# A change to a kernel

A Trainium2 kernel in raw Bass. Each change is traced through the code before it is run; then its result is given, and at the end why.

## The inputs

From the reference program:

~~~python
kernel_name = 'mk_adaln_attn_ffn_d1_seqx_r4_05c4d5'
~~~

The reference program's inputs, by name, type and shape:

~~~text
x: float32 [2, 1024, 256]
cond_1024: float32 [2, 256]
L0_cond_gate_w: float32 [768, 4]
L0_cond_gate_b: float32 [4]
L0_cond_time_w: float32 [256, 8]
L0_cond_time_b: float32 [8]
L0_cond_ew1: float32 [4, 256, 1024]
L0_cond_eb1: float32 [4, 1024]
L0_cond_ew2: float32 [4, 1024, 256]
L0_cond_eb2: float32 [4, 256]
L0_cond_sw1: float32 [256, 1024]
L0_cond_sb1: float32 [1024]
L0_cond_sw2: float32 [1024, 256]
L0_cond_sb2: float32 [256]
L0_attn_w_qkv: float32 [768, 256]
L0_attn_w_proj: float32 [256, 256]
L0_cond2_conv_b: float32 [256]
L0_cond2_Wp: float32 [256, 128]
L0_cond2_bp: float32 [128]
L0_cond2_Ws: float32 [256, 64]
L0_cond2_bs: float32 [64]
L0_cond2_A_log: float32 [64]
L0_cond2_dt_log: float32 [64]
L0_cond2_Wo: float32 [64, 256]
L0_cond2_bo: float32 [256]
L0_ffn_Wr: float32 [256, 8]
L0_ffn_br: float32 [8]
L0_ffn_W1: float32 [8, 256, 1024]
L0_ffn_W2: float32 [8, 1024, 256]
~~~

## The kernel

This version passes the check below. Parts that the changes do not touch are left out, as marked.

~~~python
from contextlib import ExitStack
import concourse.bass as bass
from concourse import mybir
F32 = mybir.dt.float32
F32R = mybir.dt.float32r
BF16 = mybir.dt.bfloat16
I32 = mybir.dt.int32
ALU = mybir.AluOpType
ACT = mybir.ActivationFunctionType
AX = mybir.AxisListType.X
P = 128
NB, L, C = 2, 1024, 256
CK = C // P
T = NB * L
LT = L // P
TT = T // P
# ... lines 17 to 26 left out
N = 64
RE = 8
NO_TOKEN = 2.0 * T
TILES = (T - RE) // P + RE
TW = TILES + TILES % 2
L3 = L // 3
REGION = [(0, L3), (L3, 2 * L3), (2 * L3, L)]
# ... lines 34 to 40 left out
def layer_kernel(nc, a, out):
    with ExitStack() as ctx:
        def sem(name):
            return ctx.enter_context(nc.semaphore(name))
        base = -(-nc.sbuf_base // 64) * 64
        ARENA = 204 * 1024
        ctx.enter_context(nc.sbuf_tensor("arena", [P, ARENA // 4], F32))
        cursor = [base]
        def sb(name, shape, dt, at=None):
            size = 1
            for s in shape[1:]:
                size *= s
            size *= 2 if dt == BF16 else 4
            if at is None:
                at = cursor
            off = at[0]
            at[0] = off + -(-size // 32) * 32
            assert at[0] <= base + ARENA, (name, at[0] - base - ARENA)
            return nc.alloc_sbuf_tensor_at(name, shape, dt, offset=off)
        ident = sb("ident", [P, P], F32)
        split_at = cursor[0]
        x_tm = sb("x_tm", [P, TT, C], F32)
        v_tm = sb("v_tm", [P, TT, C], F32)
        w_hi = sb("w_hi", [P, 4, CK * 512], F32R, [split_at])
        w_lo = sb("w_lo", [P, 4, CK * 512], F32R, [split_at + 16384])
# ... lines 66 to 69 left out
        gate_bias = sb("gate_bias", [NB, NE], F32)
        time_bias = sb("time_bias", [NB, 2 * NE], F32)
        eb2_col = sb("eb2_col", [P, CK, NE], F32)
        sb2_col = sb("sb2_col", [P, CK], F32)
        b1_col = sb("b1_col", [P, STEPS * FC], F32)
        convb_col = sb("convb_col", [P, CK], F32)
        bp_b = sb("bp_b", [P, 1], F32)
        bp_c = sb("bp_c", [P, 1], F32)
# ... lines 78 to 85 stand in the diff
        ones = sb("ones", [P, P], F32)
        iota_e = sb("iota_e", [P, RE], F32)
        iota_tok = sb("iota_tok", [P, TT], F32)
        token1 = sb("token1", [P, TT], F32)
        iota_start = sb("iota_start", [P, TW + 1], F32)
        iota_lane = sb("iota_lane", [P, P], F32)
        iota_tile = sb("iota_tile", [P, TILES], F32)
        pick_row = sb("pick_row", [NB, NB, P], F32)
# ... lines 94 to 105 left out
        route = sb("route", [P, TT, RE], F32)
# ... lines 107 to 112 left out
        stage = cursor[0]
        at = [stage]
        qk_tm = [sb(f"qk_tm{b}", [P, LT, 2 * C], F32, at) for b in range(NB)]
        x_at, x_hi, x_lo = [], [], []
        for b in range(NB):
            x_at.append(at[0])
            x_hi.append(sb(f"x_hi{b}", [P, CK, L], F32R, at))
            x_lo.append(sb(f"x_lo{b}", [P, CK, L], F32R, at))
# ... lines 121 to 131 left out
        y_hi = sb("y_hi", [P, CK, L], F32R, at)
        y_lo = sb("y_lo", [P, CK, L], F32R, at)
# ... lines 134 to 136 left out
        qkv_raw = sb("qkv_raw", [P, 3 * CK, C], F32, [stage])
        proj_raw = sb("proj_raw", [P, CK, C], F32, [stage + 8192])
        at = [x_at[0]]
        parts = [sb(f"parts_{i}", [P, 3, L], BF16, at) for i in range(2)]
        rest = sb("rest", [P, 2, 512], F32, at)
        assert at[0] <= x_at[1]
        at = [y_at]
        square = [sb(f"square_{i}", [P, 2, 3 * C], F32, at) for i in range(2)]
        ssum = sb("ssum", [P, LT, 3 * H], F32, at)
        assert at[0] <= wq_at
        pexp = [sb("pexp_0", [P, HG, L], F32, [stage]), sb("pexp_1", [P, HG, L], F32, [x_at[1]])]
        at = [after_x]
        q_stack, k_stack = [], []
        for i in range(2):
            q_stack.append(sb(f"q_stack_{i}", [TERMS * D, HG, L], BF16, at))
            k_stack.append(sb(f"k_stack_{i}", [TERMS * D, HG, L], BF16, at))
        v_ones = [sb(f"v_ones_{i}", [P, LT, HG, VW], F32, at) for i in range(2)]
        yT = sb("yT", [P, L], F32, at)
        y_tm = sb("y_tm", [P, LT, HG, D], F32, at)
        y_dot = sb("y_dot", [P, LT, HG, D], F32, at)
        assert at[0] <= y_at
        at = [wq_at]
        y_r = sb("y_r", [P, LT, HG], F32, at)
        y_d = sb("y_d", [P, LT, HG], F32, at)
        ctx_tm = sb("ctx_tm", [P, TT, C], F32, at)
        ctxT = [sb(f"ctxT_{i}", [P, 2, CK, P], F32, at) for i in range(2)]
        after_b = at[0]
        WE = 16384
        top = base + ARENA - RE * WE
        w_all = sb("w_all", [P, RE, CK * FF + FC * C], F32, [top])
        spare = (base + ARENA - after_b) // WE
# ... lines 168 to 179 stand in the diff
        re = [sb(f"re_{i}", [P, RE], F32, at) for i in range(4)]
        tl = sb("tl", [P, TILES, RE], F32, at)
        tf = sb("tf", [P, TILES], F32, at)
        sl = sb("sl", [P, TT], F32, at)
        past = sb("past", [P, TT, TW + 1], F32, at)
        in_tile = sb("in_tile", [P, TT, TW], F32, at)
        tile_of = sb("tile_of", [P, TT], F32, at)
        lane = sb("lane", [P, TT], F32, at)
        tile_hot = sb("tile_hot", [P, TT, 3, TW], F32R, at)
        prob_hi = sb("prob_hi", [P, TT], F32R, at)
# ... lines 190 to 197 stand in the diff
        xsT_hi = [sb(f"xsT_hi{i}", [P, CK, P], F32R, at) for i in range(2)]
        xsT_lo = [sb(f"xsT_lo{i}", [P, CK, P], F32R, at) for i in range(2)]
        fh = [sb(f"fh_{i}", [P, FF], F32, at) for i in range(2)]
        fhT_hi = sb("fhT_hi", [P, FC, P], F32R, at)
        fhT_lo = sb("fhT_lo", [P, FC, P], F32R, at)
        fo = [sb(f"fo_{i}", [P, C], F32, at) for i in range(2)]
        assert at[0] <= top
        psum = ctx.enter_context(nc.psum_tensor("psum", [P, 8, 512], F32))
        def bank(i):
# ... lines 207 to 212 stand in the diff
        out_rows = out.rearrange("b l c -> (b l) c")
        x_in = [sem(f"x_in{b}") for b in range(NB)]
        const_in = sem("const_in")
        wproj_in = sem("wproj_in")
# ... lines 217 to 223 stand in the diff
        hi_out = sem("hi_out")
        lo_out = sem("lo_out")
        gate_in_made = sem("gate_in_made")
        gate_logits = sem("gate_logits")
        gate_exp = sem("gate_exp")
        gate_step = sem("gate_step")
        gate_rows_made = sem("gate_rows_made")
        gate_wide = sem("gate_wide")
# ... lines 232 to 274 left out
        ctxT_out = sem("ctxT_out")
# ... lines 276 to 279 left out
        conv_done = sem("conv_done")
        seq_made = sem("seq_made")
        seq_step = sem("seq_step")
        decay_step = sem("decay_step")
        decay_e = sem("decay_e")
        neg_abs = sem("neg_abs")
        soft_log = sem("soft_log")
# ... lines 287 to 295 stand in the diff
        route_done = sem("route_done")
        onehot_done = sem("onehot_done")
        ranks_made = sem("ranks_made")
        rstep = sem("rstep")
        slots_done = sem("slots_done")
        lanes_made = sem("lanes_made")
        tokens_made = sem("tokens_made")
        tokens_known = sem("tokens_known")
        x3_stored = sem("x3_stored")
        expert_in = [sem(f"expert_in{e}") for e in range(RE)]
# ... lines 306 to 324 left out
        def wide(ap, axis, n):
            v = ap.unsqueeze(axis)
            shape = list(v.shape)
            shape[axis] = n
            return v.to_broadcast(shape)
        def after(eng, s, value):
            if not isinstance(value, int) or value > 0:
                eng.wait_ge(s, value)
        CONSTS = 6
        col = lambda ap: ap.rearrange("(k p) -> p k", p=P)
        half = [slice(N * b, N * b + N) for b in range(NB)]
        one = lambda ap: ap.rearrange("(n a) -> n a", a=1)
        late_consts = [(convb_col[:], col(a["conv_b"])), (bo_col[:], col(a["bo"])),
# ... lines 338 to 346 stand in the diff
        def quarter(e, q):
            if q < 2:
                w = w_all[:, bass.ds(e, 1), 0:CK * FF].rearrange("p e (k h n) -> p (e k) h n", k=CK, h=2)
                return w[:, :, q, :]
            a0 = CK * FF + (q - 2) * 1024
            return w_all[:, bass.ds(e, 1), a0:a0 + 1024].rearrange("p e (k n) -> p (e k) n", k=CK)
        def split_quarter(w, q):
            return w[:, q, :].rearrange("p (k n) -> p k n", k=CK)
        def steps(eng, step):
            for s in range(-2, RE - 2):
                step(s, s % 2, s // 2)
            with eng.Fori((RE - 2) // 2, (TILES - 3) // 2) as m:
# ... lines 359 to 364 left out
        def place_of_expert(eng, s):
            if is_tile(s):
                return eng.value_load(tile_i[0:1, bass.ds(s, 1)], min_val=0, max_val=RE - 1)
# ... lines 368 to 379 left out
        def _(sp):
            for b in range(NB):
                sp.dma_start(x_tm[:, b * LT:(b + 1) * LT, :],
                             a["x"][b].rearrange("(i p) c -> p i c", p=P)).then_inc(x_in[b], 16)
            sp.dma_start(qkv_raw[:], a["w_qkv"].rearrange("(r p) c -> p r c", p=P)).then_inc(wproj_in, 16)
            sp.dma_start(proj_raw[:], a["w_proj"].rearrange("(r p) c -> p r c", p=P)).then_inc(wproj_in, 16)
            chosen = {}
            def load_pair(s, i, k):
                n = 4 * s + 2 * i + k
                after(sp, w_split, 2 * n - 2)
# ... lines 390 to 396 left out
                sp.dma_start(raw1[k][:], w1.rearrange("(k p) f -> p k f", p=P)[:, :, bass.ds(f0, 2 * P)])\
                    .then_inc(raw_in[k], 16)
                sp.dma_start(raw2[k][:], w2.rearrange("(f p) c -> p f c", p=P)[:, bass.ds(f0 // P, 2), :])\
                    .then_inc(raw_in[k], 16)
            def store_parts(b, k):
                u = 4 * b + k
                sp.wait_ge(part3, 2 * u + 2 if b == 0 else 8 + k + 1)
                sp.dma_start(parts_d[b, k].rearrange("s p n -> p s n"), parts[u % 2][:])\
                    .then_inc(parts_out[u % 2], 16)
            sp.dma_start(b1_col[:, 0:FC], col(a["sb1"]),
                         allow_slow_non_contiguous=True).then_inc(b1_in, 16)
            for dst, src in ((eb2_col[:, 0, :], a["eb2"][:, 0:P].rearrange("e p -> p e")),
                             (eb2_col[:, 1, :], a["eb2"][:, P:C].rearrange("e p -> p e")),
                             (sb2_col[:], col(a["sb2"]))):
# ... lines 411 to 417 stand in the diff
                    for s1 in range(1, STEPS):
                        src = a["sb1"]
                        if s1 % 3:
                            b, k = s1 // 3, s1 % 3 - 1
                            chosen[s1] = sp.value_load(expert_i[0:1, b, k:k + 1], min_val=0, max_val=NE - 1)
                            src = a["eb1"][bass.ds(chosen[s1], 1), :].rearrange("e f -> (e f)")
                        sp.dma_start(b1_col[:, s1 * FC:(s1 + 1) * FC], col(src),
# ... lines 425 to 431 left out
            def load_stacks(g):
# ... lines 433 to 435 left out
                if g >= 2:
                    sp.wait_ge(scored, HG * LT * (g - 1))
                for kk, (stack, order) in enumerate(((q_stack, Q_PART), (k_stack, K_PART))):
                    if g < 2 or hg % 2 == 0:
                        u = 4 * b + cq + 2 * kk
                        sp.wait_ge(parts_out[u % 2], 16 * (u // 2 + 1))
                    for t, s in enumerate(order):
                        sp.dma_start(stack[g % 2][D * t:D * t + D, :, :],
                                     parts_d[b, cq + 2 * kk, s, r, :].rearrange("(j d) n -> d j n", j=HG))\
                            .then_inc(stack_in[g % 2], 16)
            def load_expert(e):
                at_e = w_all[:, RE - 1 - e, :]
                sp.dma_start(at_e[:, 0:CK * FF].rearrange("p (k f) -> p k f", k=CK),
                             a["W1"][e].rearrange("(k p) f -> p k f", p=P)).then_inc(expert_in[e], 16)
                sp.dma_start(at_e[:, CK * FF:].rearrange("p (f c) -> p f c", f=FC),
                             a["W2"][e].rearrange("(f p) c -> p f c", p=P)).then_inc(expert_in[e], 16)
            sp.wait_ge(unit_done, 2 * FC * STEPS)
# ... lines 453 to 459 left out
                    for e in range(spare):
                        load_expert(e)
            for b in range(NB):
                sp.wait_ge(x2_done, (b + 1) * LT // 2)
                sp.dma_start(x2_d[b * L:(b + 1) * L, :].rearrange("(i p) c -> p i c", p=P),
                             x_tm[:, b * LT:(b + 1) * LT, :]).then_inc(x2_stored, 16)
            sp.wait_ge(proj_made, TT // 2)
# ... lines 467 to 476 stand in the diff
            sp.wait_ge(x2s_in[0], 16)
            for e in range(RE - under_route, RE):
                load_expert(e)
            sp.wait_ge(x2_stored, 16 * NB)
            for i in range(2):
                sp.wait_ge(out_stored[i], 16 * ((TILES + 1 - i) // 2))
        @block.gpsimd
        def _(pool):
            steps = [0]
            def link(ins):
                steps[0] += 1
                ins.then_inc(pool_step, 1)
                pool.wait_ge(pool_step, steps[0])
# ... lines 490 to 496 stand in the diff
            pool.affine_select(out=tri[:], in_=tri[:], compare_op=ALU.is_gt, fill=0.0, base=0,
                               pattern=[[1, P]], channel_multiplier=-1)
            pool.affine_select(out=pick_row[:], in_=pick_row[:], compare_op=ALU.not_equal, fill=1.0, base=0,
                               pattern=[[-1, NB], [0, P]], channel_multiplier=1)
            pool.iota(iota_e[:], pattern=[[1, RE]], base=0, channel_multiplier=0,
                      allow_small_or_imprecise_dtypes=True)
            pool.iota(iota_tok[:], pattern=[[P, TT]], base=0, channel_multiplier=0,
                      allow_small_or_imprecise_dtypes=True)
            pool.iota(iota_start[:], pattern=[[P, TW + 1]], base=0, channel_multiplier=0,
# ... lines 506 to 512 left out
            def split_quad(q):
                for k in range(4):
# ... lines 515 to 518 left out
                    after(pool, unit_done, 2 * u - 6)
# ... lines 520 to 536 left out
            for g in range(GROUPS):
# ... lines 538 to 541 left out
                    pool.wait_ge(v_base, 3 + g)
                pool.tensor_copy(v_ones[g % 2][:, :, :, 0:D],
                                 v_tm[:, b * LT:(b + 1) * LT, hg * HG * D:(hg + 1) * HG * D]
                                 .rearrange("p i (j d) -> p i j d", j=HG)).then_inc(v_ready, 1)
                if g == 1:
                    for n in range(LT // 2):
                        after(pool, summed, 4 + n - 1)
                        q2, v2 = qk_tm[1][:, 2 * n:2 * n + 2, :], v_tm[:, LT + 2 * n:LT + 2 * n + 2, :]
# ... lines 550 to 563 stand in the diff
                                        bounds_check=T - 1, oob_is_err=False).then_inc(done, 16)
            def load_x3(s):
                after(pool, xs_turned, s - 1)
                gather(xs[s % 2][:], x3_d, s, xs_in[s % 2])
            def load_x2(s):
                after(pool, fo_out, s - 1)
                gather(x2s[s % 2][:], x2_d, s, x2s_in[s % 2])
            load_x3(0)
# ... lines 572 to 574 left out
            for s in range(TILES):
# ... lines 576 to 580 left out
                pool.indirect_dma_start(out=out_rows,
                                        out_offset=bass.IndirectOffsetOnAxis(ap=token_s[:, s:s + 1], axis=0),
                                        in_=fo[s % 2][:], in_offset=None,
                                        bounds_check=T - 1, oob_is_err=False).then_inc(out_stored[s % 2], 16)
        @block.scalar
        def _(act):
            for dst, src in ((cond_col[:, 0, :], a["cond"][:, 0:P].rearrange("b p -> p b")),
# ... lines 588 to 590 left out
                             (gate_bias[:], a["gate_b"].partition_broadcast(NB)),
                             (time_bias[:], a["time_b"].partition_broadcast(NB))):
                act.dma_start(dst, src, allow_slow_non_contiguous=True).then_inc(const_in, 16)
            def hi_parts(m):
# ... lines 595 to 603 left out
                act.copy(dst, src).then_inc(hi_out, 1)
# ... lines 605 to 612 left out
            def gelu_quad(q, between=None, turns_from=None):
                for k in range(8):
# ... lines 615 to 618 left out
                    after(act, h_split, v - 3)
                    act.sem_inc(act_passed, 1)
                    act.activation(hid[k % 4][:], bank(k % 4), ACT.Gelu_apprx_tanh,
                                   bias=b1_col[:, bass.ds(4 * q + k // 2, 1)]).then_inc(gelu_done, 1)
# ... lines 623 to 626 left out
            def qkv_to_sbuf(b):
                for i in range(LT):
                    act.wait_ge(qkv_made, b * LT + i + 1)
                    act.copy(qk_tm[b][:, i, :], bank(2 * i % 4))
                    act.copy(v_tm[:, b * LT + i, :], bank((2 * i + 1) % 4)[:, 0:C]).then_inc(qkv_out, 1)
            def y_out(b):
# ... lines 633 to 635 left out
                after(act, normed, 4 * b)
                for n in range(4):
                    t, c = n // 2, n % 2
                    for x0, x1, r in CUTS[t]:
                        ins = act.activation(y_hi[:, c, 512 * t + x0:512 * t + x1], bank(4 + n)[:, x0:x1],
                                             ACT.Identity, bias=bias_col[:, c, b, r:r + 1])
# ... lines 642 to 650 left out
            def squares(n):
                act.wait_ge(qkv_out, 2 * n + 2)
                after(act, summed, n - 1)
# ... lines 654 to 656 left out
            def first_part(w):
                act.wait_ge(turned, w + 1)
                after(act, parts_out[w // 2 % 2], 16 * (w // 4))
                act.copy(parts[w // 2 % 2][:, 0, 512 * (w % 2):512 * (w % 2) + 512], bank(0 if w % 2 else 2))\
                    .then_inc(part1, 1)
            def second_part(w):
                act.wait_ge(rest1, w + 1)
                act.copy(parts[w // 2 % 2][:, 1, 512 * (w % 2):512 * (w % 2) + 512], rest[:, w % 2, :])\
# ... lines 665 to 678 left out
            def exps(g):
                for u in range(HG * LT):
# ... lines 681 to 683 left out
                    if j == 0:
                        after(act, av_done, LT * g + mt - 1)
# ... lines 686 to 696 left out
            act.wait_ge(late_in, 16 * LATE)
            def ctx_to_sbuf(w):
                act.wait_ge(ctx_turned, w + 1)
                after(act, proj_made, w - 1)
                act.copy(ctxT[w % 2][:].rearrange("p i k n -> p (i k n)"), bank(w % 2))\
                    .then_inc(ctxT_out, 1)
            def x2_to_sbuf(w):
                c, s = w % 2, slice(512 * (w // 2), 512 * (w // 2) + 512)
                act.wait_ge(x2_turned, w + 1)
                act.activation(convT[:, c, s], x2_bank(w), ACT.Identity, bias=convb_col[:, c:c + 1],
                               scale=cond_col[:, c, 1:2])
                act.copy(x2T[:, c, s], x2_bank(w)).then_inc(x2T_out, 1)
            for w in range(4):
                ctx_to_sbuf(w)
            for w in range(4):
                x2_to_sbuf(w)
            for w in range(4, 7):
                ctx_to_sbuf(w)
# ... lines 715 to 722 stand in the diff
                act.activation(gate_e[:, c], gate_e[:, c], ACT.Exp).then_inc(soft_exp, 1)
            act.wait_ge(decay_e, 1)
            act.activation(decay[:, 2:4], decay[:, 2:4], ACT.Ln, bias=1.0).then_inc(decay_e, 1)
            for n in range(2):
                c = slice(512 * n, 512 * n + 512)
                act.wait_ge(soft_exp, n + 1)
                act.activation(gate_e[:, c], gate_e[:, c], ACT.Ln, bias=1.0).then_inc(soft_log, 1)
            for n in range(2):
# ... lines 731 to 747 stand in the diff
                if is_tile(s + 1):
                    act.wait_ge(w1_used, 2 * s + 4)
                    after(act, fh_turned, s)
                    act.activation(fh[1 - i][:].rearrange("p (h n) -> p h n", h=2),
                                   psum[:, 2 * (1 - i):2 * (1 - i) + 2, :], ACT.Gelu).then_inc(fh_out, 1)
                if is_tile(s + 2):
                    if not isinstance(s, int) or s != -2:
                        x_hi_part(s + 2, i)
                    if isinstance(s, int) and s + 2 < RE:
                        act.wait_ge(expert_in[s + 2], 32)
                    for h in range(2):
                        after(act, w1_used, 2 * s + 3 + h)
                        act.sem_inc(act_passed, 1)
                        act.copy(split_quarter(w_hi, h), quarter(e2, h)).then_inc(w1_hi, 1)
                    if isinstance(s, int) and s == -2:
                        x_hi_part(0, 0)
                if is_tile(s + 1):
                    for q in range(2):
                        after(act, w2_used, 2 * s + 1 + q)
                        act.sem_inc(act_passed, 1)
                        act.copy(split_quarter(w_hi, 2 + q), quarter(e1, 2 + q)).then_inc(w2_hi, 1)
                        if q == 0:
                            act.wait_ge(fh_turned, s + 2)
                            after(act, w2_used, 2 * s + 2)
                            for h in range(2):
                                act.copy(fhT_hi[:, 4 * h:4 * h + 4, :].rearrange("p f n -> p (f n)"), bank(4 + h))\
                                    .then_inc(fhT_hi_out, 1)
            def x_hi_part(s, i):
                act.wait_ge(xs_turned, s + 1)
# ... lines 777 to 783 stand in the diff
        @block.vector
        def _(dve):
            def chain(s):
                n = [0]
                def link(ins):
                    n[0] += 1
                    ins.then_inc(s, 1)
                    dve.wait_ge(s, n[0])
# ... lines 792 to 823 left out
            link(dve.tensor_scalar(gate_in[:, 0], gate_in[:, 0], 1.0 / L, None, ALU.mult))
            dve.tensor_scalar(gate_in[:, 1:3], gate_in[:, 1:3], 1.0 / (L - L3), None, ALU.mult)\
# ... lines 826 to 862 left out
            def split_quad(q, between=None, turns_from=None):
                for k in range(8):
# ... lines 865 to 868 left out
                    after(dve, unit_done, v - 3)
# ... lines 870 to 901 left out
            link(dve.tensor_tensor(eb2w[:], wide(eb2_col[:], 2, NB), wide(picked[:, :, 4:8], 1, CK), ALU.mult))
            of = [eb2w[:, :, :, e] for e in range(NE)]
            bias = [bias_col[:, :, :, r] for r in range(3)]
            link(dve.tensor_tensor(bias[2], of[0], of[3], ALU.add))
            link(dve.tensor_tensor(bias[0], bias[2], of[1], ALU.add))
            link(dve.tensor_tensor(bias[1], bias[2], of[2], ALU.add))
            link(dve.tensor_tensor(bias[2], bias[0], of[2], ALU.add))
            for b in range(NB):
                ins = dve.tensor_tensor(bias_col[:, :, b, :], bias_col[:, :, b, :], wide(sb2_col[:], 2, 3), ALU.add)
# ... lines 911 to 914 left out
            dve.wait_ge(late_in, 16 * LATE)
# ... lines 916 to 919 left out
            def sum_squares(b, n):
                dve.wait_ge(squared[b], n + 1)
                after(dve, normed, 4 * b)
# ... lines 923 to 931 left out
            def norm(b, n):
# ... lines 933 to 936 left out
                dve.tensor_tensor(qk, qk, wide(ssum[:, 2 * n:2 * n + 2, 0:2 * H], 3, D), ALU.mult)\
                    .then_inc(normed, 1)
            def take_rest(w):
                dve.wait_ge(part1, w + 1)
                after(dve, part3, w - 1)
# ... lines 942 to 980 left out
            def take_output(g):
                dve.wait_ge(av_done, LT * (g + 1))
                after(dve, y_turned, g)
                dve.tensor_copy(yT[:].rearrange("p (h n) -> p h n", h=2), psum[:, 6:8, :]).then_inc(yT_out, 1)
            def finish_group(b, hg):
                g = (H // HG) * b + hg
                after(dve, ctx_done, g)
# ... lines 988 to 993 left out
                dve.tensor_tensor(y_tm[:], y[:, :, :, 0:D], wide(y_r[:], 3, D), ALU.mult).then_inc(y_read, 1)
# ... lines 995 to 1002 left out
                dve.tensor_tensor(y_dot[:], v, wide(y_d[:], 3, D), ALU.mult).then_inc(post_step, 1)
# ... lines 1004 to 1023 left out
            dve.wait_ge(late_in, 16 * LATE)
# ... lines 1025 to 1029 left out
            def past_tap(b):
                dve.wait_ge(x2T_out, 4 * b + 4)
                for c in range(CK):
                    s = slice(b * L + 1, (b + 1) * L)
                    ins = stt(convT[:, c, s], x2T[:, c, b * L:(b + 1) * L - 1], cond_col[:, c, 0:1],
                              convT[:, c, s], ALU.mult, ALU.add)
                ins.then_inc(conv_done, 1)
            take_output(GROUPS - 1)
            for w in range(3):
                add_x(w)
            finish_group(1, H // HG - 1)
            add_x(3)
            past_tap(0)
# ... lines 1043 to 1048 stand in the diff
                dve.wait_ge(seq_made, n + 1)
                link(dve.tensor_scalar(seq_u[:, c], bank(2 + n), bs_col[:, 0:1], None, ALU.add))
            for n in range(2):
                c = slice(512 * n, 512 * n + 512)
                dve.wait_ge(seq_made, n + 3)
                link(dve.tensor_scalar(gate_b[:, c], bank(n), bp_b[:, 0:1], None, ALU.add))
                stt(gate_e[:, c], gate_b[:, c], -1.0, gate_b[:, c], ALU.mult, ALU.min).then_inc(neg_abs, 1)
            dve.wait_ge(decay_e, 2)
# ... lines 1057 to 1059 left out
            for n in range(2):
                c = slice(512 * n, 512 * n + 512)
                dve.wait_ge(soft_log, n + 1)
                link(stt(gate_b[:, c], gate_b[:, c], 0.0, gate_e[:, c], ALU.max, ALU.add))
                link(stt(gate_b[:, c], gate_b[:, c], decay[:, 5:6], seq_u[:, c], ALU.mult, ALU.mult))
                link(dve.tensor_tensor_scan(gate_e[:, c], decay[:, 6:7].to_broadcast([P, 512]), gate_b[:, c],
                                            gate_e[:, 511:512] if n else 0.0, ALU.mult, ALU.add))
                dve.wait_ge(tanh_done, n + 1)
                dve.tensor_tensor(seq_u[:, c], gate_e[:, c], gate_c[:, c], ALU.mult).then_inc(state_out, 1)
# ... lines 1069 to 1075 stand in the diff
            link(stt(rt[1][:], rt[0][:], -float(RE), wide(iota_e[:], 1, TT), ALU.mult, ALU.add))
            link(dve.tensor_reduce(sl[:], rt[1][:], AX, ALU.min))
            stt(onehot[:], wide(iota_e[:], 1, TT), -float(RE), wide(sl[:], 2, RE), ALU.add, ALU.is_equal)\
                .then_inc(onehot_done, 1)
            link(dve.tensor_copy(prob_hi[:], prob[:]))
            link(dve.tensor_tensor(prob_lo[:], prob[:], prob_hi[:].bitcast(F32), ALU.subtract))
            dve.wait_ge(ranks_made, 1)
            within = bank(0)[:, 0:TT * RE].rearrange("p (i e) -> p i e", e=RE)
            link(dve.tensor_copy(rt[3][:].rearrange("p i e -> p (i e)"), bank(1)[:, 0:TT * RE]))
# ... lines 1085 to 1093 left out
            link(dve.tensor_tensor(rk[0][:], wide(running[:, TT - 1, :], 2, TT), wide(iota_tok[:], 1, RE),
# ... lines 1095 to 1097 left out
            link(dve.tensor_tensor_scan(re[2][:], ones[:, 0:RE], re[1][:], 0.0, ALU.mult, ALU.add))
            link(dve.tensor_tensor(re[3][:], re[2][:], re[1][:], ALU.subtract))
            link(stt(rt[8][:], wide(re[3][:], 1, TT), float(P), rt[1][:], ALU.mult, ALU.add))
            link(dve.tensor_tensor(rt[0][:], rt[8][:], onehot[:], ALU.mult))
            link(dve.tensor_reduce(sl[:], rt[0][:], AX, ALU.add))
            link(dve.tensor_tensor(past[:], wide(sl[:], 2, TW + 1), wide(iota_start[:], 1, TT), ALU.is_ge))
            dve.tensor_reduce(tile_of[:], past[:, :, 1:TW], AX, ALU.add)
            link(dve.tensor_tensor(in_tile[:], past[:, :, 0:TW], past[:, :, 1:], ALU.subtract))
            link(stt(lane[:], tile_of[:], -float(P), sl[:], ALU.mult, ALU.add))
            dve.tensor_tensor(tile_hot[:, :, 0, :], in_tile[:], wide(token1[:], 2, TW), ALU.mult)
            dve.tensor_tensor(tile_hot[:, :, 1, :], in_tile[:], wide(prob_hi[:].bitcast(F32), 2, TW), ALU.mult)
            dve.tensor_tensor(tile_hot[:, :, 2, :], in_tile[:], wide(prob_lo[:], 2, TW), ALU.mult)
            for n in range(2):
                i8 = slice(8 * n, 8 * n + 8)
                dve.tensor_tensor(lane_hot[:, i8, :], wide(lane[:, i8], 2, P), wide(iota_lane[:], 1, 8),
                                  ALU.is_equal).then_inc(lanes_made, 1)
            link(dve.tensor_tensor(tl[:], wide(iota_tile[:], 2, RE), wide(re[2][:], 1, TILES), ALU.is_ge))
            link(dve.tensor_reduce(tf[:], tl[:], AX, ALU.add))
            link(dve.tensor_scalar(tf[:], tf[:], float(RE - 1), None, ALU.min))
            dve.tensor_scalar(tile_i[:], tf[:], -1.0, float(RE - 1), ALU.mult, ALU.add).then_inc(slots_done, 1)
# ... lines 1118 to 1121 left out
            link(dve.tensor_copy(prob_s[:], bank(2)[:, 2 * TW:2 * TW + TILES]))
            link(dve.tensor_tensor(prob_s[:], bank(2)[:, TW:TW + TILES], prob_s[:], ALU.add))
# ... lines 1124 to 1150 left out
            def x_lo_part(s, i):
                dve.wait_ge(x_hi_out, s + 1)
                dve.tensor_tensor(xsT_lo[i][:].rearrange("p k n -> p (k n)"), bank(6)[:, 0:C],
                                  xsT_hi[i][:].rearrange("p k n -> p (k n)").bitcast(F32), ALU.subtract)\
                    .then_inc(x_lo_out, 1)
            def o_tile(s, i, m):
                dve.wait_ge(w2_used, 2 * s + 2)
                dve.wait_ge(x2s_in[i], 16 * m + 16)
# ... lines 1159 to 1165 stand in the diff
        def _(pe):
            pe.wait_ge(consts_made, 1)
            for m in range(12):
                if m == 0 or m == 4:
                    pe.wait_ge(x_in[m // 4], 16)
                if m == 8:
                    pe.wait_ge(wproj_in, 32)
                if m >= 8:
                    pe.wait_ge(lo_out, m - 6)
                for n in range(4):
# ... lines 1176 to 1183 left out
                    ins = pe.transpose(bank(m if m < 8 else m - 7)[:, n * P:(n + 1) * P], src, ident[:])
# ... lines 1185 to 1198 left out
            def up(b, v, k):
# ... lines 1200 to 1202 left out
                after(pe, gelu_done, v - 3)
# ... lines 1204 to 1230 left out
            def turn_qk(w, q, k):
                pe.wait_ge(normed, 4)
                pe.wait_ge(gelu_done, 8 * q + k - 1)
                for n in range(4):
                    ins = pe.transpose(bank((k + 2) % 4)[:, n * P:(n + 1) * P],
                                       qk_tm[0][:, 4 * (w % 2) + n, (w // 2) * P:(w // 2 + 1) * P], ident[:])
# ... lines 1237 to 1281 left out
            def turn(g, r):
                pe.wait_ge(yT_out, g + 1)
                for i in range(LT):
                    ins = pe.transpose(psum[:, 2 * r + i // 4, (i % 4) * P:(i % 4 + 1) * P],
                                       yT[:, i * P:(i + 1) * P], ident[:])
                ins.then_inc(y_turned, 1)
            def turn_b(k, r):
                pe.wait_ge(normed, 8)
                for i in range(LT):
                    ins = pe.transpose(psum[:, 2 * r + i // 4, (i % 4) * P:(i % 4 + 1) * P],
                                       qk_tm[1][:, i, k * P:(k + 1) * P], ident[:])
# ... lines 1293 to 1318 left out
            def values(g, i, mt, h):
                if h == 0:
                    pe.wait_ge(exp_done, PER * g + HG * (mt + 1))
                    if mt == 0:
                        pe.wait_ge(v_ready, g + 1)
                        after(pe, yT_out, g)
# ... lines 1325 to 1358 left out
            def turn_ctx(w):
                pe.wait_ge(ctx_done, 4 if w < 4 else 8)
                after(pe, ctxT_out, w - 1)
                for n in range(4):
                    ins = pe.transpose(bank(w % 2)[:, n * P:(n + 1) * P],
                                       ctx_tm[:, 2 * w + n // 2, (n % 2) * P:(n % 2 + 1) * P], ident[:])
# ... lines 1365 to 1367 left out
            def project(w):
                pe.wait_ge(ctxT_out, w + 1)
                after(pe, x2_done, w - 1)
# ... lines 1371 to 1375 left out
            def turn_x2(w):
# ... lines 1377 to 1379 left out
                after(pe, x2T_out, w - 3)
                for n in range(4):
                    ins = pe.transpose(x2_bank(w)[:, n * P:(n + 1) * P],
                                       x_tm[:, 4 * (w // 2) + n, (w % 2) * P:(w % 2 + 1) * P], ident[:])
# ... lines 1384 to 1390 left out
            for w in range(4):
                turn_x2(w)
            turn_ctx(4)
            for w in range(4, TT // 2):
                if w + 1 < TT // 2:
                    turn_ctx(w + 1)
                project(w)
# ... lines 1398 to 1405 stand in the diff
                              start=(k == 0), stop=(k == n - 1))
            pe.wait_ge(late_in, 16 * LATE)
            pe.wait_ge(x2T_out, TT // 2)
# ... lines 1409 to 1414 stand in the diff
                            s = slice(b * L + 512 * n, b * L + 512 * n + 512)
                            ins = pe.matmul(psum[half[b], 2 * k + n, :], w[:, c, :], src[:, c, s],
# ... lines 1417 to 1452 stand in the diff
                    pe.wait_ge(lanes_made, i // 8 + 1)
                ins = pe.matmul(bank(2)[:, 0:3 * TW], lane_hot[:, i, :],
                                tile_hot[:, i].rearrange("p a s -> p (a s)"), start=(i == 0), stop=(i == TT - 1))
            ins.then_inc(tokens_made, 1)
            def turn_x(s, i, n):
                pe.wait_ge(xs_in[i], 16 * n)
                after(pe, x_lo_out, s)
                for c in range(CK):
                    ins = pe.transpose(bank(6)[:, c * P:(c + 1) * P], xs[i][:, c * P:(c + 1) * P], ident[:])
                ins.then_inc(xs_turned, 1)
            def expert_up(s, i):
                pe.wait_ge(x_lo_out, s + 1)
                after(pe, fh_out, s - 1)
# ... lines 1466 to 1472 left out
            def turn_h(s, i):
                pe.wait_ge(fh_out, s + 1)
                after(pe, fhT_lo_out, 2 * s)
                for f in range(FC):
                    ins = pe.transpose(psum[:, 4 + f // 4, (f % 4) * P:(f % 4 + 1) * P],
                                       fh[i][:, f * P:(f + 1) * P], ident[:])
                ins.then_inc(fh_turned, 1)
            def expert_down(s, i):
                after(pe, fo_out, s)
# ... lines 1482 to 1507 left out
_INS = {"x": "x", "cond": "cond_1024", "gate_w": "L0_cond_gate_w", "gate_b": "L0_cond_gate_b",
# ... lines 1509 to 1511 left out
        "conv_b": "L0_cond2_conv_b", "Wp": "L0_cond2_Wp", "bp": "L0_cond2_bp", "Ws": "L0_cond2_Ws",
        "bs": "L0_cond2_bs", "A_log": "L0_cond2_A_log", "dt_log": "L0_cond2_dt_log", "Wo": "L0_cond2_Wo",
        "bo": "L0_cond2_bo", "Wr": "L0_ffn_Wr", "br": "L0_ffn_br", "W1": "L0_ffn_W1", "W2": "L0_ffn_W2"}
def kernel(**inputs):
# ... lines 1516 to 1525 left out
    out = nc.dram_tensor("out_0", (NB, L, C), F32, kind="ExternalOutput").ap()
# ... lines 1527 to 1529 left out
~~~

## The check

Each version is built for the chip and then run in the instruction-level simulator with its race detector on. The run must end, and the outputs must be finite and agree with the reference within bounds. A version can fail by a data race, a semaphore race, a deadlock, NaN or inf, wrong values, a read of memory that it has not written, or a refusal by the build. The simulator fills memory that was never written with NaN and refuses most reads of bytes that still belong to an earlier tile. The race detector takes semaphore waits and drains, with what follows from them, as order. Queue order serves between TensorE's matmuls and transposes, except in the row-tile case below; on another engine it does not order a compute instruction's write after an earlier compute instruction's read, whatever the distance. It also counts as data races, when nothing orders them, two engines on one PSUM bank and 32-partition quadrant, reads included; two matmuls from different row tiles of one tiling mode into one bank and quadrant; and two Pool instructions in which different Q7 cores both read or both write the same 16 partitions, the cores being counted from each operand's start partition. A wait on an engine's compute instruction covers its earlier compute instructions. Most reads of SBUF or PSUM bytes last written under another tensor's name are refused, padding included.

## Change 1, to the kernel above

~~~diff
--- before.py
+++ after.py
@@ -78,8 +78,13 @@
         bs_col = sb("bs_col", [P, 1], F32)
         wp_sb = sb("wp_sb", [P, CK, 2 * N], F32)
         ws_sb = sb("ws_sb", [P, CK, N], F32)
-        wo_sb = sb("wo_sb", [P, NB, C], F32)
+        wo_sb = sb("wo_sb", [P, C], F32)
         bo_col = sb("bo_col", [P, CK], F32)
+        bo_wide = sb("bo_wide", [P, CK, P], F32)
+        bo_row = sb("bo_row", [P, 2, C], F32)
+        woT = sb("woT", [P, CK, P], F32)
+        wowr = sb("wowr", [P, NB, RE], F32)
+        blr_row = sb("blr_row", [P, RE], F32)
         wr_sb = sb("wr_sb", [P, CK, RE], F32)
         br_row = sb("br_row", [P, RE], F32)
         tri = sb("tri", [P, P], F32)
@@ -168,12 +173,15 @@
         at = [stage]
         x2T = sb("x2T", [P, CK, T], F32, at)
         convT = sb("convT", [P, CK, T], F32, at)
+        lane_hot = sb("lane_hot", [P, TT, P], F32R, at)
+        under_route = -(-(at[0] - top) // WE)
+        at = [split_at + 16384]
         gate_b = sb("gate_b", [P, L], F32, at)
         gate_e = sb("gate_e", [P, L], F32, at)
         seq_u = sb("seq_u", [P, L], F32, at)
         gate_c = sb("gate_c", [P, L], F32, at)
-        x3T = sb("x3T", [P, CK, T], F32, [stage])
-        x3_tm = sb("x3_tm", [P, TT, C], F32, [stage + 16384])
+        x3_tm = sb("x3_tm", [P, TT, C], F32, [stage])
+        at = [stage + 16384]
         rt = [sb(f"rt_{i}", [P, TT, RE], F32, at) for i in range(9)]
         onehot = rt[2]
         rk = [sb(f"rk_{i}", [P, RE, TT], F32, at) for i in range(2)]
@@ -190,8 +198,7 @@
         prob_lo = sb("prob_lo", [P, TT], F32, at)
         no_token = sb("no_token", [P, TILES], F32, at)
         token_f = sb("token_f", [P, TILES], F32, at)
-        lane_hot = sb("lane_hot", [P, TT, P], F32R, [stage + 32768])
-        under_route = -(-(at[0] - top) // WE)
+        assert at[0] <= stage + 32768
         at = [stage]
         xs = [sb(f"xs_{i}", [P, C], F32, at) for i in range(2)]
         x2s = [sb(f"x2s_{i}", [P, C], F32, at) for i in range(2)]
@@ -207,6 +214,8 @@
             return psum[:, i, :]
         def x2_bank(w):
             return bank((2, 3, 6, 7)[w % 4])
+        def x3_bank(w):
+            return (0, 1, 2, 3, 4, 5, 0, 1)[w]
         parts_d = nc.dram_tensor("parts_d", [NB, 4, 3, P, L], BF16).ap()
         x3_d = nc.dram_tensor("x3_d", [T, C], F32).ap()
         x2_d = nc.dram_tensor("x2_d", [T, C], F32).ap()
@@ -217,7 +226,6 @@
         b1_in = sem("b1_in")
         bias_in = sem("bias_in")
         late_in = sem("late_in")
-        wo_base = sem("wo_base")
         consts_made = sem("consts_made")
         pool_step = sem("pool_step")
         setup_filled = sem("setup_filled")
@@ -287,9 +295,13 @@
         soft_exp = sem("soft_exp")
         tanh_done = sem("tanh_done")
         state_out = sem("state_out")
-        x3T_made = sem("x3T_made")
-        x3T_out = sem("x3T_out")
-        x3_turned = sem("x3_turned")
+        wo_turned = sem("wo_turned")
+        wo_out = sem("wo_out")
+        wowr_made = sem("wowr_made")
+        wowr_out = sem("wowr_out")
+        bo_base = sem("bo_base")
+        bo_spread = sem("bo_spread")
+        x3_made = sem("x3_made")
         x3_out = sem("x3_out")
         logits_made = sem("logits_made")
         logits_out = sem("logits_out")
@@ -338,9 +350,11 @@
                        (wp_sb[:], a["Wp"].rearrange("(k p) n -> p k n", p=P)),
                        (ws_sb[:], a["Ws"].rearrange("(k p) n -> p k n", p=P)),
                        (wr_sb[:], a["Wr"].rearrange("(k p) e -> p k e", p=P)),
-                       (br_row[:], a["br"].partition_broadcast(P))]
+                       (br_row[:], a["br"].partition_broadcast(P)),
+                       (bo_row[0:1, 0, :], a["bo"].rearrange("(a n) -> a n", a=1)),
+                       (bo_row[0:1, 1, :], a["bo"].rearrange("(a n) -> a n", a=1))]
         for b in range(NB):
-            late_consts += [(wo_sb[half[b], b, :], a["Wo"]), (bp_b[half[b], :], one(a["bp"][0:N])),
+            late_consts += [(wo_sb[half[b], :], a["Wo"]), (bp_b[half[b], :], one(a["bp"][0:N])),
                             (bp_c[half[b], :], one(a["bp"][N:2 * N])), (bs_col[half[b], :], one(a["bs"])),
                             (decay[half[b], 0:1], one(a["A_log"])), (decay[half[b], 1:2], one(a["dt_log"]))]
         LATE = len(late_consts)
@@ -411,7 +425,7 @@
                 sp.dma_start(dst, src, allow_slow_non_contiguous=True).then_inc(bias_in, 16)
             for s in range(STEPS):
                 if s == 1:
-                    sp.wait_ge(wo_base, 1)
+                    sp.wait_ge(bo_base, 1)
                     for dst, src in late_consts:
                         sp.dma_start(dst, src, allow_slow_non_contiguous=True).then_inc(late_in, 16)
                     sp.wait_ge(experts_known, 1)
@@ -467,10 +481,12 @@
             sp.wait_ge(ctxT_out, TT // 2)
             for e in range(spare, RE - under_route):
                 load_expert(e)
-            for b in range(NB):
-                sp.wait_ge(x3_out, (b + 1) * LT // 2)
-                sp.dma_start(x3_d[b * L:(b + 1) * L, :].rearrange("(i p) c -> p i c", p=P),
-                             x3_tm[:, b * LT:(b + 1) * LT, :]).then_inc(x3_stored, 16)
+            x3_rows = x3_d.rearrange("(b n i p) c -> n p b i c", b=NB, n=2, p=P)
+            for n in range(2):
+                sp.wait_ge(x3_out, (n + 1) * TT // 4)
+                for b in range(NB):
+                    i0 = b * LT + LT // 2 * n
+                    sp.dma_start(x3_rows[n][:, b], x3_tm[:, i0:i0 + LT // 2, :]).then_inc(x3_stored, 16)
             sp.wait_ge(tokens_known, 1)
             for i in range(2):
                 sp.wait_ge(xs_in[i], 16)
@@ -490,7 +506,8 @@
             pool.memset(ident[:], 0.0)
             pool.memset(ones[:], 1.0)
             pool.memset(tri[:], 1.0)
-            pool.memset(wo_sb[:], 0.0).then_inc(wo_base, 1)
+            pool.memset(wowr[:], 0.0)
+            pool.memset(bo_row[:], 0.0).then_inc(bo_base, 1)
             link(pool.memset(pick_row[:], 0.0))
             pool.affine_select(out=ident[:], in_=ident[:], compare_op=ALU.not_equal, fill=1.0, base=0,
                                pattern=[[-1, P]], channel_multiplier=1)
@@ -550,14 +567,16 @@
                         pool.tensor_tensor(square[n % 2][:, :, 0:2 * C], q2, q2, ALU.mult)
                         pool.tensor_tensor(square[n % 2][:, :, 2 * C:], v2, v2, ALU.mult)\
                             .then_inc(squared[1], 1)
-            pool.wait_ge(x3_turned, TT // 2)
+            pool.wait_ge(late_in, 16 * LATE)
+            pool.tensor_copy(bo_wide[:], wide(bo_col[:], 2, P)).then_inc(bo_spread, 1)
+            pool.wait_ge(x3_out, TT // 2)
             for i in range(2):
                 pool.memset(xs[i][:], 0.0)
                 pool.memset(x2s[i][:], 0.0).then_inc(rows_base, 1)
             pool.wait_ge(rows_base, 2)
             pool.wait_ge(tokens_known, 1)
             pool.wait_ge(x2_stored, 16 * NB)
-            pool.wait_ge(x3_stored, 16 * NB)
+            pool.wait_ge(x3_stored, 16 * 2 * NB)
             def gather(dst, src, s, done):
                 pool.indirect_dma_start(out=dst, out_offset=None, in_=src[:, :],
                                         in_offset=bass.IndirectOffsetOnAxis(ap=token_s[:, s:s + 1], axis=0),
@@ -715,8 +734,13 @@
             x2_to_sbuf(4)
             x2_to_sbuf(5)
             ctx_to_sbuf(7)
+            act.wait_ge(wo_turned, 1)
+            act.copy(woT[:].rearrange("p k n -> p (k n)"), bank(0)[:, 0:C]).then_inc(wo_out, 1)
             x2_to_sbuf(6)
             x2_to_sbuf(7)
+            act.wait_ge(wowr_made, 1)
+            for b in range(NB):
+                act.copy(wowr[half[b], b, :], bank(0)[half[b], C:C + RE]).then_inc(wowr_out, 1)
             for n in range(2):
                 c = slice(512 * n, 512 * n + 512)
                 act.wait_ge(neg_abs, n + 1)
@@ -731,17 +755,13 @@
                 c = slice(512 * n, 512 * n + 512)
                 act.wait_ge(seq_made, 5 + n)
                 act.activation(gate_c[:, c], bank(4 + n), ACT.Tanh, bias=bp_c[:, 0:1]).then_inc(tanh_done, 1)
-            for w in range(8):
-                n, b, c = w // 4, w // 2 % 2, w % 2
-                act.wait_ge(x3T_made, w + 1)
-                act.activation(x3T[:, c, b * L + 512 * n:b * L + 512 * n + 512], bank(w % 4), ACT.Identity,
-                               bias=bo_col[:, c:c + 1]).then_inc(x3T_out, 1)
             act.wait_ge(logits_out, 1)
             act.activation(route[:], route[:], ACT.Sigmoid).then_inc(route_done, 1)
             for w in range(TT // 2):
-                act.wait_ge(x3_turned, w + 1)
-                act.copy(x3_tm[:, 2 * w:2 * w + 2, 0:C], bank(3 + w % 4).rearrange("p (i c) -> p i c", i=2))\
-                    .then_inc(x3_out, 1)
+                b, i = w % 2, w // 2 * 2
+                act.wait_ge(x3_made, w // 2 + 1)
+                act.copy(x3_tm[:, b * LT + i:b * LT + i + 2, :],
+                         bank(x3_bank(w)).rearrange("p (i c) -> p i c", i=2)).then_inc(x3_out, 1)
             def act_step(s, i, m):
                 e1 = place_of_expert(act, s + 1)
                 e2 = place_of_expert(act, s + 2)
@@ -777,7 +797,7 @@
                 after(act, w1_used, 2 * s - 2)
                 act.copy(xsT_hi[i][:].rearrange("p k n -> p (k n)"), bank(6)[:, 0:C]).then_inc(x_hi_out, 1)
             act.activation(act_warm[:], ones[0:1, 0:1], ACT.Gelu)
-            act.wait_ge(x3_stored, 16 * NB)
+            act.wait_ge(x3_stored, 16 * 2 * NB)
             act.wait_ge(x2_stored, 16 * NB)
             act.wait_ge(slots_done, 1)
             steps(act, act_step)
@@ -1043,6 +1063,8 @@
             for w in range(4, TT // 2):
                 add_x(w)
             past_tap(1)
+            dve.wait_ge(wowr_out, NB)
+            dve.tensor_tensor(blr_row[:], bank(0)[:, C + RE:C + 2 * RE], br_row[:], ALU.add).then_inc(wowr_out, 1)
             link = chain(seq_step)
             for n in range(2):
                 c = slice(512 * n, 512 * n + 512)
@@ -1069,7 +1091,7 @@
             link = chain(rstep)
             dve.wait_ge(logits_made, 1)
             dve.tensor_tensor(route[:], bank(7)[:, 0:TT * RE].rearrange("p (i e) -> p i e", e=RE),
-                              wide(br_row[:], 1, TT), ALU.add).then_inc(logits_out, 1)
+                              wide(blr_row[:], 1, TT), ALU.add).then_inc(logits_out, 1)
             dve.wait_ge(route_done, 1)
             link(dve.tensor_reduce(prob[:], route[:], AX, ALU.max))
             link(dve.tensor_tensor(rt[0][:], route[:], wide(prob[:], 2, RE), ALU.is_equal))
@@ -1159,7 +1181,7 @@
                 after(dve, out_stored[i], 16 * m)
                 stt(fo[i][:], bank(7)[:, 0:C], prob_s[:, bass.ds(s, 1)], x2s[i][:], ALU.mult, ALU.add)\
                     .then_inc(fo_out, 1)
-            dve.wait_ge(x3_stored, 16 * NB)
+            dve.wait_ge(x3_stored, 16 * 2 * NB)
             steps(dve, dve_step)
             o_tile(TILES - 1, 0, TILES // 2)
         @block.tensor
@@ -1398,8 +1420,22 @@
                 if w == 5:
                     turn_x2(4)
                     turn_x2(5)
+            pe.wait_ge(late_in, 16 * LATE)
+            pe.wait_ge(ctxT_out, TT // 2)
+            for c in range(CK):
+                ins = pe.transpose(bank(0)[:, c * P:(c + 1) * P], wo_sb[:, c * P:(c + 1) * P], ident[:])
+            ins.then_inc(wo_turned, 1)
             turn_x2(6)
             turn_x2(7)
+            pe.wait_ge(bo_spread, 1)
+            pe.wait_ge(wo_out, 1)
+            for c in range(CK):
+                ins = pe.matmul(bank(0)[:, C + RE:C + 2 * RE], bo_wide[:, c, :], wr_sb[:, c, :],
+                                start=(c == 0), stop=(c == CK - 1))
+            for c in range(CK):
+                ins = pe.matmul(bank(0)[:, C:C + RE], woT[:, c, :], wr_sb[:, c, :],
+                                start=(c == 0), stop=(c == CK - 1))
+            ins.then_inc(wowr_made, 1)
             def keep_warm(n):
                 for k in range(n):
                     pe.matmul(bank(6), ident[:], projT[:].rearrange("p k c -> p (k c)"),
@@ -1409,6 +1445,7 @@
             for k, w, src in ((1, ws_sb[:], x2T), (0, wp_sb[:, :, 0:N], convT), (2, wp_sb[:, :, N:2 * N], convT)):
                 if k == 0:
                     pe.wait_ge(conv_done, NB)
+                    pe.wait_ge(wowr_out, NB + 1)
                 for n in range(2):
                     for c in range(CK):
                         for b in range(NB):
@@ -1417,36 +1454,40 @@
                                             start=(c == 0), stop=(c == CK - 1))
                     ins.then_inc(seq_made, 1)
             keep_warm(4)
-            for w in range(8):
-                n, b, c = w // 4, w // 2 % 2, w % 2
-                if w % 4 == 0:
-                    pe.wait_ge(state_out, n + 1)
-                after(pe, x3T_out, w - 3)
-                pe.matmul(bank(w % 4), wo_sb[:, b, c * P:(c + 1) * P], seq_u[:, 512 * n:512 * n + 512],
-                          start=True, stop=True).then_inc(x3T_made, 1)
+            def bias_x3(u):
+                for b in range(NB):
+                    pe.matmul(bank(x3_bank(2 * u + b)), ones[:], bo_row[:].rearrange("p i c -> p (i c)"),
+                              start=True, stop=False)
+            def make_x3(u):
+                for n in range(2):
+                    for b in range(NB):
+                        i = 2 * u + n
+                        ins = pe.matmul(bank(x3_bank(2 * u + b))[:, n * C:(n + 1) * C],
+                                        seq_u[half[b], i * P:(i + 1) * P], wo_sb[half[b], :],
+                                        start=False, stop=(n == 1))
+                ins.then_inc(x3_made, 1)
+            pe.wait_ge(neg_abs, 2)
+            pe.wait_ge(tanh_done, 2)
+            for u in range(3):
+                bias_x3(u)
+            logits = bank(7)[:, 0:TT * RE].rearrange("p (b i e) -> p i b e", b=NB, e=RE)
             for n in range(2):
-                for b in range(NB):
-                    pe.wait_ge(x3T_out, 4 * n + 2 * b + 2)
-                    for i in range(b * LT + 4 * n, b * LT + 4 * n + 4):
-                        for c in range(CK):
-                            ins = pe.matmul(bank(7)[:, i * RE:(i + 1) * RE], x3T[:, c, i * P:(i + 1) * P],
-                                            wr_sb[:, c, :], start=(c == 0), stop=(c == CK - 1))
+                pe.wait_ge(state_out, n + 1)
+                for i in range(4 * n, 4 * n + 4):
+                    ins = pe.matmul(logits[:, i], seq_u[:, i * P:(i + 1) * P], wowr[:], start=True, stop=True)
             ins.then_inc(logits_made, 1)
+            for u in range(3):
+                make_x3(u)
+            pe.wait_ge(x3_out, 2)
+            bias_x3(3)
+            make_x3(3)
             def rank():
+                pe.wait_ge(x3_out, TT // 2)
                 pe.wait_ge(onehot_done, 1)
                 flat = onehot[:].rearrange("p i e -> p (i e)")
                 pe.matmul(bank(0)[:, 0:TT * RE], tri[:], flat, start=True, stop=True)
                 pe.matmul(bank(1)[:, 0:TT * RE], ones[:], flat, start=True, stop=True).then_inc(ranks_made, 1)
-            for w in range(TT // 2):
-                if w == 4:
-                    rank()
-                after(pe, x3_out, w - 3)
-                for n in range(4):
-                    i, c = 2 * w + n // 2, n % 2
-                    ins = pe.transpose(bank(3 + w % 4)[:, n * P:(n + 1) * P],
-                                       x3T[:, c, i * P:(i + 1) * P], ident[:])
-                ins.then_inc(x3_turned, 1)
-            pe.wait_ge(x3_out, TT // 2)
+            rank()
             keep_warm(7)
             for i in range(TT):
                 if i % 8 == 0:
~~~

### Trace

1. The hunks, in order.
 - Constants: `wo_sb` becomes [P, C]. `bo_wide`, `bo_row`, `woT`, `wowr`, `blr_row` are new.
 - Arena: `lane_hot` follows `convT`. `gate_b`, `gate_e`, `seq_u`, `gate_c` move to `split_at + 16384`. `x3T` goes, `x3_tm` moves to `[stage]`, the routing tiles start at `stage + 16384`, and `under_route` is taken earlier.
 - `x3_bank` is added. Semaphores `wo_base`, `x3T_made`, `x3T_out`, `x3_turned` go; `wo_turned`, `wo_out`, `wowr_made`, `wowr_out`, `bo_base`, `bo_spread`, `x3_made` come.
 - SP: two more late DMAs; the x3 store becomes four DMAs.
 - Pool: memsets of `wowr` and `bo_row`, `bo_wide` spread, a wait on `x3_out` in place of `x3_turned`, and `x3_stored` at 64.
 - ACT: copies of `woT` and `wowr`, direct copies into `x3_tm`.
 - DVE: `blr_row`.
 - PE: Wo transpose, Wo·Wr and bo·Wr in bank 0, bias plus row-tiled x3 matmuls, logits from `seq_u`, rank moved.

2. Routing tile space. TILES is 15 + 8 = 23 and TW is 24. In bytes: rt 4608, rk 1024, re 128, tl 736, tf 96, sl 64, past 1600, in_tile 1536, tile_of 64, lane 64, tile_hot 4608, prob_hi 64, prob_lo 64, no_token 96, token_f 96. The sum is 14848, below the 16384 that `assert at[0] <= stage + 32768` allows. The total below `stage` contains left-out lines, so the expert assert cannot be formed.

3. Does `under_route` reach zero? `top` is base + 77824, and `at[0]` is stage + 40960. ident, x_tm and v_tm alone take 33280 bytes, and the printed constants carry `stage` past 36864, so it is at least 1. The experts loaded earlier lie above `lane_hot`. Their older users there, such as `x_hi` and `pexp_1`, are finished before `proj_made` and `ctxT_out` reach 8.

4. `gate_*` over `v_tm`. Four tiles of 4096 bytes cover its 16384 exactly. DVE reads v in `finish_group`, then issues `past_tap(1)`. PE waits `conv_done`, and `seq_made` 3 and up follow it; but is the first `seq_u` write, after `seq_made` 1, covered? PE waits `x2T_out` 8 before k=1, and `wowr_out`, `conv_done` only before k=0. `seq_u` sits at v_tm bytes 8192–12287, which are rows 8 to 11 of batch 1, read by the last `finish_group`. DVE itself waits `wowr_out` 2, from ACT. ACT follows PE's `wowr_made`, which rests on turn_x2 and on `ctxT_out` 8; that last needs `ctx_done` 8, made at the end of `finish_group`. This closes for the v read there, since a wait on an engine's compute instruction covers its earlier compute instructions.

5. Bank 0 in the new PE block. Transposes follow `ctxT_out` 8, so ACT has read banks 0 and 1. The matmuls wait `wo_out` 1, and the two accumulation groups run one after another on disjoint columns. ACT reads after `wowr_made`; DVE reads after `wowr_out` 2 and raises it to 3; PE waits `NB + 1` = 3 before `seq` writes bank 0. No two engines meet there, and no wait can be met by the wrong increment.

6. First writes of constants. `bo_row` is zeroed, `bo_base` covers the earlier `wowr` memset, and SP then loads row 0. `ones` times `bo_row` yields bo on every partition for both 256-column halves. `wowr[half[b], b]` receives Wo·Wr for its own half while the rest stays zero, so the logits of the two batches stay separate.

7. x3 matmuls. For u=0, b=0 writes bank 0 from rows 0–63 and b=1 writes bank 1 from rows 64–127; u=2 uses banks 4 and 5; u=3 uses 0 and 1 after `x3_out` 2. Each bank sees one half-array row tile only. `bias_x3` opens with start=True over 512 columns, so the later start=False matmuls add, as the Trainium skill's "PSUM — Partial Sum Buffer" states. Earlier readers of banks 0–5 are covered by `neg_abs` 2 and `tanh_done` 2.

8. `x3_tm` over `x2T`. ACT writes it after `x3_made`, behind all PE reads of `x2T`; DVE's `past_tap` reads are behind `conv_done`. Closed.

9. What overlays `x3_tm` next? `at = [stage]` then `xs` (two of 1024 bytes) and `x2s` (two of 1024 bytes): stage + 0 to 4095. `x3_tm` now begins at `[stage]`, each i taking 1024 bytes, so these are i = 0 to 3. In the old layout `x3_tm` sat at stage + 16384, clear of them.
 SP's n=0, b=0 transfer reads `x3_tm[:, 0:4, :]` after `x3_out` 4 and increments `x3_stored`. Pool does `pool.wait_ge(x3_out, TT // 2)`, then `pool.memset(xs[i][:], 0.0)` and `pool.memset(x2s[i][:], 0.0)`. Is the DMA read complete by then? `x3_out` counts only ACT copies. Pool's `pool.wait_ge(x3_stored, 16 * 2 * NB)` comes after the memsets, and `rows_base` only orders the memsets themselves. The other waits before the memsets (`late_in`, the group waits) concern earlier work.
 "DMA: Bandwidth & Descriptors" in the Trainium skill says only the full completion count shows that a transfer is done. Nothing orders the store's read before the memset's write of the same 4096 bytes.

10. Remaining waits. `x3_stored` reaches 4·16 = 64, matching ACT, DVE and Pool. `w_lo` over `seq_u` comes after that count. ACT's eight `x3_out` copies need `x3_made` 1 to 4, and copies 0 and 1 free banks 0 and 1 for u=3, so no cycle forms.

11. Ranking. The unordered pair in step 9 exists on every schedule: SP's store reads `x3_tm` while Pool's memset of `xs`/`x2s` is released by `x3_out` alone. A store delayed until after the memset could instead be refused as a foreign read, but the store is released earlier, so the data race is the likelier first report. The forecast is a data race.

Verdict before the run: it fails with a data race (chance of passing: 4 in 100).

### Result

The version failed with a data race.

~~~text
RaceCondition: Single-core race (core 0)
WRITE(xs_0_208) without proper synchronization with prior op READ(x3_tm_180) that updates None to 16, but this WRITE only waited on None >= 0. The prior op is SDMA packets on HWDGE queue of SP (qSPDynamicHW) engines 0,1,2,3,4,5,6,7,8,9,10,11,12,13,14,15 (#201 on engine 0).
Prior Instruction I-644 :  SP DMACopy wait:S[x3_out]>=4 out=[dt.float32@x3_d_set:[[256, 128], [32768, 4], [1, 256]]] in=[dt.float32@x3_tm_180_set:[[4096, 128], [256, 4], [1, 256]]] queue=qSPDynamicHW mode=Copy oob_is_err=True cce_op=AluOpType.bypass single_packet=False ant_dge_precooked=True  update:S[x3_stored]+=16
Current Instruction I-811 :  PL Memset wait:S[x3_out]>=8 out=[dt.float32@xs_0_208_set:[[256, 128], [1, 256]]] mode=Const constant=0 
~~~

## Trying a fix

Step 9 found this fault. I-644 is SP's n=0, b=0 store, released at `x3_out` 4 and adding 16 to `x3_stored`; I-811 is Pool's memset of `xs_0`, waiting only on `x3_out` 8. Hence the detector's 16 against 0. Pool's wait for 64 must precede the memsets.

~~~diff
--- before.py
+++ after.py
@@ -571,4 +571,5 @@
             pool.tensor_copy(bo_wide[:], wide(bo_col[:], 2, P)).then_inc(bo_spread, 1)
             pool.wait_ge(x3_out, TT // 2)
+            pool.wait_ge(x3_stored, 16 * 2 * NB)
             for i in range(2):
                 pool.memset(xs[i][:], 0.0)
@@ -577,5 +578,4 @@
             pool.wait_ge(tokens_known, 1)
             pool.wait_ge(x2_stored, 16 * NB)
-            pool.wait_ge(x3_stored, 16 * 2 * NB)
             def gather(dst, src, s, done):
                 pool.indirect_dma_start(out=dst, out_offset=None, in_=src[:, :],
~~~

The count of 64 needs all four stores complete, so every read of `x3_tm` under `xs` and `x2s` precedes the memsets, and the gathers stay behind the same wait. SP issues the stores before it waits for `tokens_known` or `xs_in`, so no cycle with Pool forms. The remaining risk is a second fault in the later expert phase or in the values, which this race hid; the printed counts and overlays there look closed. Chance of passing: 87 in 100.

The patched version passed the check.

The run confirms the moved wait in the simulator; it was not run on a chip. The patch cures the fault: 64 needs the full 16 of all four stores, so the first store's read is over. It gives up only the overlap of Pool's four memsets with the stores, since Pool already waited for that count before the gathers. No other place to mend shows in the printed lines, and the change is kept whole.

## Why change 1 failed

The deciding rule, that only a DMA's full count shows completion, is in the Trainium skill, "DMA: Bandwidth & Descriptors". In the kernel before the change, `x3_tm` stood at `stage + 16384`; the low bytes held `x3T`, and Pool's wait on `x3_turned` covered its readers. On a chip the early memsets could send zeros into `x3_d`, which the gathers read (not run).

The trace in hindsight. Step 9 decided it, and the message confirms its pair of accesses. The sums recount: 14848 bytes in step 2, 77824 and 40960 in step 3, rows 8 to 11 in step 4, a count of 64 in step 10. Step 3 on the older users above `lane_hot`, step 4 on the inside of `finish_group`, and step 10 on who writes `w_lo` rest partly on left-out lines. The patched version's pass supports the parts it leaves in place, such as the bank 0 block, the bias with start=True and the row-tiled x3 matmuls, in the simulator only.

To carry over. When a change moves a buffer that a DMA stores from, list every tile that later overlays its new bytes, and check that each first writer is ordered after the store's read of them, for instance after its full completion count, by its own wait or through another engine's, and not merely after the semaphore that released the store.
